# Moving the local pass's inverse square roots from GpSimd to ScalarE and VectorE, with a reordered turn schedule and one shared VectorE link counter

A Trainium2 kernel in raw Bass, reviewed for correctness before it was run.

## The reference

~~~python
import numpy as np
import jax
import jax.numpy as jnp
def _softmax(x, axis=-1):
    return jax.nn.softmax(x, axis=axis)
def _gelu(x):
    return jax.nn.gelu(x, approximate=True)
def _silu(x):
    return jax.nn.silu(x)
def _sigmoid(x):
    return jax.nn.sigmoid(x)
def _layernorm(x, axis=-1, eps=1e-05):
    m = jnp.mean(x, axis=axis, keepdims=True)
    v = jnp.var(x, axis=axis, keepdims=True)
    return (x - m) / jnp.sqrt(v + eps)
def _scatter_add(tgt, idx, src, axis=0):
    return tgt.at[idx].add(src)
def _segment_sum(src, seg, n):
    return jax.ops.segment_sum(src, seg, n)
kernel_name = 'mk_gnn_resnorm_d2_gnn_r64_321876'
def setup_inputs(seed: int=0):
    np.random.seed(seed)
    _w = jnp.asarray
    def _rec_inputs():
        import jax
        import jax.numpy as jnp
        _gk = jax.random.key(seed)
        x = -0.000202 + 1 * jax.random.normal(jax.random.fold_in(_gk, 1), (50000, 128), jnp.float32)
        src = jax.random.randint(jax.random.fold_in(_gk, 2), (25000,), 0, 50000, jnp.int32)
        dst = jnp.minimum((50000 * jax.random.uniform(jax.random.fold_in(_gk, 3), (25000,)) ** 2.0).astype(jnp.int32), 49999)
        _o = jnp.argsort(dst, stable=True)
        src = src[_o]
        dst = dst[_o]
        edge_attr_32 = 0.000196303 + 1.00016 * jax.random.normal(jax.random.fold_in(_gk, 11), (25000, 32), jnp.float32)
        return (x, src, dst, edge_attr_32)
    x, src, dst, edge_attr_32 = _rec_inputs()
    def _L0_gnn_setup():
        import jax, jax.numpy as jnp
        import numpy as np
        N_NODES = 50000
        N_EDGES = 12500
        NINP = 128
        D2 = 2 * NINP
        EPS = 1e-12
        def _l2norm(x):
            n = jnp.sqrt(jnp.sum(x * x, axis=-1, keepdims=True))
            return x / jnp.maximum(n, EPS)
        def _gcn_conv(x, W, b, src, dst, dinv):
            h = x @ W
            norm = dinv[src] * dinv[dst]
            agg = jax.ops.segment_sum(h[src] * norm[:, None], dst, num_segments=x.shape[0])
            agg = agg + (dinv * dinv)[:, None] * h
            return agg + b
        key = jax.random.key(seed)
        ks = jax.random.split(key, 11)
        s1 = 1.0 / np.sqrt(NINP)
        s2 = 1.0 / np.sqrt(D2)
        return {'node_embedding': jax.random.normal(ks[0], (N_NODES, NINP), jnp.float32), 'edge_index': jax.random.randint(ks[1], (2, N_EDGES), 0, N_NODES, dtype=jnp.int64), 'W1': jax.random.normal(ks[2], (NINP, D2), jnp.float32) * s1, 'b1': jnp.zeros((D2,), jnp.float32), 'Wf1': jax.random.normal(ks[3], (D2, D2), jnp.float32) * s2, 'bf1': jnp.zeros((D2,), jnp.float32), 'Wf2': jax.random.normal(ks[4], (D2, D2), jnp.float32) * s2, 'bf2': jnp.zeros((D2,), jnp.float32), 'W2': jax.random.normal(ks[5], (D2, NINP), jnp.float32) * s2, 'b2': jnp.zeros((NINP,), jnp.float32)}
    _L0_gnn_all = _L0_gnn_setup()
    _L0_gnn_in = {k: v for k, v in _L0_gnn_all.items() if k in ('W1', 'b1', 'Wf1', 'bf1', 'Wf2', 'bf2', 'W2', 'b2')}
    del _L0_gnn_all
    def _L1_gnn_setup():
        import jax, jax.numpy as jnp
        import numpy as np
        N, E = (50000, 12500)
        D_IN, HID, H, C, E_DIM = (128, 128, 4, 32, 32)
        key = jax.random.key(seed)
        ks = jax.random.split(key, 16)
        def lin(k, fan_in, fan_out):
            return jax.random.normal(k, (fan_in, fan_out), jnp.float32) / np.sqrt(fan_in)
        return {'x': jax.random.normal(ks[0], (N, D_IN), jnp.float32), 'edge_index': jax.random.randint(ks[1], (2, E), 0, N, jnp.int32), 'edge_attr': jax.random.normal(ks[2], (E, E_DIM), jnp.float32), 'Wq': lin(ks[3], D_IN, HID), 'bq': jnp.zeros((HID,), jnp.float32), 'Wk': lin(ks[4], D_IN, HID), 'bk': jnp.zeros((HID,), jnp.float32), 'Wv': lin(ks[5], D_IN, HID), 'bv': jnp.zeros((HID,), jnp.float32), 'We': lin(ks[6], E_DIM, HID), 'Wskip': lin(ks[7], D_IN, HID), 'bskip': jnp.zeros((HID,), jnp.float32), 'W1': lin(ks[8], HID, HID), 'b1': jnp.zeros((HID,), jnp.float32), 'W2': lin(ks[9], HID, HID), 'b2': jnp.zeros((HID,), jnp.float32)}
    _L1_gnn_all = _L1_gnn_setup()
    _L1_gnn_in = {k: v for k, v in _L1_gnn_all.items() if k in ('Wq', 'bq', 'Wk', 'bk', 'Wv', 'bv', 'We', 'Wskip', 'bskip', 'W1', 'b1', 'W2', 'b2')}
    del _L1_gnn_all
    return {'x': x, 'src': src, 'dst': dst, 'edge_attr_32': edge_attr_32, 'L0_gnn_W1': _L0_gnn_in['W1'], 'L0_gnn_b1': _L0_gnn_in['b1'], 'L0_gnn_Wf1': _L0_gnn_in['Wf1'], 'L0_gnn_bf1': _L0_gnn_in['bf1'], 'L0_gnn_Wf2': _L0_gnn_in['Wf2'], 'L0_gnn_bf2': _L0_gnn_in['bf2'], 'L0_gnn_W2': _L0_gnn_in['W2'], 'L0_gnn_b2': _L0_gnn_in['b2'], 'L1_gnn_Wq': _L1_gnn_in['Wq'], 'L1_gnn_bq': _L1_gnn_in['bq'], 'L1_gnn_Wk': _L1_gnn_in['Wk'], 'L1_gnn_bk': _L1_gnn_in['bk'], 'L1_gnn_Wv': _L1_gnn_in['Wv'], 'L1_gnn_bv': _L1_gnn_in['bv'], 'L1_gnn_We': _L1_gnn_in['We'], 'L1_gnn_Wskip': _L1_gnn_in['Wskip'], 'L1_gnn_bskip': _L1_gnn_in['bskip'], 'L1_gnn_W1': _L1_gnn_in['W1'], 'L1_gnn_b1': _L1_gnn_in['b1'], 'L1_gnn_W2': _L1_gnn_in['W2'], 'L1_gnn_b2': _L1_gnn_in['b2']}
def reference(x, src, dst, edge_attr_32, L0_gnn_W1, L0_gnn_b1, L0_gnn_Wf1, L0_gnn_bf1, L0_gnn_Wf2, L0_gnn_bf2, L0_gnn_W2, L0_gnn_b2, L1_gnn_Wq, L1_gnn_bq, L1_gnn_Wk, L1_gnn_bk, L1_gnn_Wv, L1_gnn_bv, L1_gnn_We, L1_gnn_Wskip, L1_gnn_bskip, L1_gnn_W1, L1_gnn_b1, L1_gnn_W2, L1_gnn_b2):
    import jax
    import jax.numpy as jnp
    def _L0_gnn_ref(node_embedding, edge_index, W1, b1, Wf1, bf1, Wf2, bf2, W2, b2):
        import jax, jax.numpy as jnp
        import numpy as np
        N_NODES = 50000
        N_EDGES = 12500
        NINP = 128
        D2 = 2 * NINP
        EPS = 1e-12
        def _l2norm(x):
            n = jnp.sqrt(jnp.sum(x * x, axis=-1, keepdims=True))
            return x / jnp.maximum(n, EPS)
        def _gcn_conv(x, W, b, src, dst, dinv):
            h = x @ W
            norm = dinv[src] * dinv[dst]
            agg = jax.ops.segment_sum(h[src] * norm[:, None], dst, num_segments=x.shape[0])
            agg = agg + (dinv * dinv)[:, None] * h
            return agg + b
        src, dst = (edge_index[0], edge_index[1])
        n = node_embedding.shape[0]
        deg = jax.ops.segment_sum(jnp.ones(src.shape[0], node_embedding.dtype), dst, num_segments=n) + 1.0
        dinv = jax.lax.rsqrt(deg)
        x = _gcn_conv(node_embedding, W1, b1, src, dst, dinv)
        x = _l2norm(x)
        def f(z):
            z1 = _gcn_conv(z, Wf1, bf1, src, dst, dinv)
            z1 = _l2norm(z1)
            return _gcn_conv(z1, Wf2, bf2, src, dst, dinv) + z
        k1 = f(x)
        k2 = f(x + 0.5 * k1)
        k3 = f(x + 0.5 * k2)
        k4 = f(x + k3)
        x = x + (k1 + 2.0 * k2 + 2.0 * k3 + k4) / 6.0
        return _gcn_conv(x, W2, b2, src, dst, dinv)
    def _L1_gnn_ref(x, edge_index, edge_attr, Wq, bq, Wk, bk, Wv, bv, We, Wskip, bskip, W1, b1, W2, b2):
        import jax, jax.numpy as jnp
        import numpy as np
        N, E = (50000, 12500)
        D_IN, HID, H, C, E_DIM = (128, 128, 4, 32, 32)
        src, dst = (edge_index[0], edge_index[1])
        n = x.shape[0]
        q = (x @ Wq + bq).reshape(n, H, C)
        k = (x @ Wk + bk).reshape(n, H, C)
        v = (x @ Wv + bv).reshape(n, H, C)
        e = (edge_attr @ We).reshape(-1, H, C)
        kj = k[src] + e
        vj = v[src] + e
        alpha = jnp.einsum('ehc,ehc->eh', q[dst], kj) / np.sqrt(C)
        amax = jax.ops.segment_max(alpha, dst, num_segments=n)
        amax = jnp.where(jnp.isfinite(amax), amax, 0.0)
        ex = jnp.exp(alpha - amax[dst])
        denom = jax.ops.segment_sum(ex, dst, num_segments=n)
        alpha = ex / (denom[dst] + 1e-16)
        agg = jax.ops.segment_sum(vj * alpha[:, :, None], dst, num_segments=n)
        out = agg.reshape(n, HID) + (x @ Wskip + bskip)
        h = jax.nn.gelu(out @ W1 + b1, approximate=True)
        h = jax.nn.gelu(h @ W2 + b2, approximate=True)
        return out + h
    edge_index = jnp.stack([src, dst])
    x = _layernorm(x + _L0_gnn_ref(x, edge_index, L0_gnn_W1, L0_gnn_b1, L0_gnn_Wf1, L0_gnn_bf1, L0_gnn_Wf2, L0_gnn_bf2, L0_gnn_W2, L0_gnn_b2), axis=-1)
    x = _layernorm(x + _L1_gnn_ref(x, edge_index, edge_attr_32, L1_gnn_Wq, L1_gnn_bq, L1_gnn_Wk, L1_gnn_bk, L1_gnn_Wv, L1_gnn_bv, L1_gnn_We, L1_gnn_Wskip, L1_gnn_bskip, L1_gnn_W1, L1_gnn_b1, L1_gnn_W2, L1_gnn_b2), axis=-1)
    return x
_drawn_inputs = setup_inputs
def setup_inputs(seed=0):
    import zlib
    import numpy as np
    out = dict(_drawn_inputs(seed))
    spreads = {'L0_gnn_b1': (0.0, 0.364),
     'L0_gnn_bf1': (0.0, 0.1),
     'L0_gnn_bf2': (0.0, 0.1),
     'L0_gnn_b2': (0.0, 0.1),
     'L1_gnn_bq': (0.0, 0.731),
     'L1_gnn_bk': (0.0, 0.8),
     'L1_gnn_bv': (0.0, 0.1),
     'L1_gnn_bskip': (0.0, 0.1),
     'L1_gnn_b1': (0.0, 0.308),
     'L1_gnn_b2': (0.0, 0.1)}
    factors = {}
    for name, (base, spread) in spreads.items():
        noise = np.random.default_rng([zlib.crc32(name.encode()), seed]).standard_normal(out[name].shape)
        drawn = base * np.exp(spread * noise) if base else spread * noise
        out[name] = jnp.asarray(drawn.astype(out[name].dtype))
    for name, factor in factors.items():
        out[name] = (out[name] * factor).astype(out[name].dtype)
    return out
~~~

## The kernel before

This version passed the check below.

Parts that the change does not touch are left out, as marked.

~~~python
import concourse.bass as bass
from concourse import mybir
F32 = mybir.dt.float32
F32R = mybir.dt.float32r
F16 = mybir.dt.float16
I32 = mybir.dt.int32
ALU = mybir.AluOpType
ACT = mybir.ActivationFunctionType
AX = mybir.AxisListType
P = 128
NODES, EDGES = 50000, 25000
D, H2 = 128, 256
HEADS, HC, ED = 4, 32, 32
TE = -(-EDGES // P)
TL = -(-(-(-NODES // P) - TE) // 8) * 8
TN = TE + TL
SLOTS, NPAD = TE * P, TN * P
QUARTER = TN // 4
LATE = 2 * QUARTER
OWN_ISSUED = 9
L2_EPS, LN_EPS, DEN_EPS = 1e-12, 1e-5, 1e-16
NEG = -3.0e38
RK = (0.5, 0.5, 1.0)
# ... lines 24 to 81 left out
ALPHA, BETA, GAMMA = 16.25 / 6, 10.25 / 6, 4 / 6
Y_OF = (0.75, 1.75, 2.75)
C_OF = (0.25, 0.75, 1.75)
SQUARE = (4.0, 2.0, 1.0, 4.0)
BIAS_AT = {"b1": (0, 640), "bf1": (640, 896), "half": (896, 1152), "c0": (1152, 1408), "c1": (1408, 1664),
           "c2": (1664, 1920), "g": (1920, 2048), "b2": (2048, 2176)}
BIASES = 2176
# ... lines 89 to 105 left out
def gnn_kernel(nc, a, out):
    tensors = {}
    def sb(name, shape, dt=F32):
        return nc.alloc_sbuf_tensor(name, list(shape), dt)
    def dram(name, shape, dt=F32):
        return nc.dram_tensor(name, list(shape), dt, kind="Internal").ap()
    class Sems(dict):
        def __missing__(self, name):
            self[name] = nc.alloc_semaphore(name)
            return self[name]
    S = Sems()
# ... lines 117 to 142 left out
    psum = [nc.alloc_psum_tensor(f"bank{i}", [P, 512], F32) for i in range(8)]
    from contextlib import ExitStack
    m = dict(locals(), **tensors)
    with ExitStack() as kept:
        with ExitStack() as weighing:
            def held(name, shape, dt=F32):
                m[name] = weighing.enter_context(nc.sbuf_tensor(name, list(shape), dt, side="right"))
# ... lines 150 to 154 left out
            with ExitStack() as passing:
                def early(name, shape, dt=F32):
                    m[name] = passing.enter_context(nc.sbuf_tensor(name, list(shape), dt))
# ... lines 158 to 165 left out
            m["sums_all"] = kept.enter_context(nc.sbuf_tensor("sums_all", [P, TE, P], F32))
# ... lines 167 to 169 left out
def prepare(nc, a, S, counts, m):
# ... lines 171 to 173 left out
    def sb(name, shape, dt=F32):
        return ctx.enter_context(nc.sbuf_tensor(name, list(shape), dt))
    with ctx:
        src_i, dst_i, dst_f, own_three = (m[n] for n in ("src_i", "dst_i", "dst_f", "own_three"))
        Q = QUARTER
# ... lines 179 to 221 left out
        hot_row = sb("hot_row", [P, 2, 4, P], F16)
        found = sb("found", [P, 2, TN])
        found_turned = sb("found_turned", [Q, 2, 4 * P])
        base_of = sb("base_of", [Q, 2, 4])
        hot_base = sb("hot_base", [Q, 2, 4, TN])
        late = sb("late", [P, LATE])
        pos_rows = sb("pos_rows", [Q, 4, P, 2], I32)
        own_rows = sb("own_rows", [Q, 4, P, 2], I32)
        late_rows = sb("late_rows", [Q, 2, P, 2], I32)
        hot_deg, hot_tile, hot_part = psum[0], psum[1], psum[2]
        turns = TE // 4
        ph = counts.phase(turns, {"hot": 4, "hot_lead": 4, "counted": 4}, ring=2)
        NV = [0]
        with nc.Block() as block:
            @block.sync
            def _(sp):
                sp.dma_start(dst_i[:], a["dst"]).then_inc(S["edges_in"], 16)
                sp.dma_start(next_i[:], a["dst_next"]).then_inc(S["edges_in"], 16)
                sp.dma_start(src_i[:], a["src"]).then_inc(S["edges_in"], 16)
                sp.wait_ge(S["filled"], 1)
                for i, row in enumerate((P - 1, 0)):
                    sp.dma_start(m["last_dst"][0:TE // 2, i:i + 1],
                                 a["dst"][row:row + 1, :].rearrange("o (j i) -> i j o", i=2)[i],
                                 allow_slow_non_contiguous=True).then_inc(S["last_out"], 16)
            @block.gpsimd
# ... lines 247 to 272 left out
            def _(dve):
                def link(ins):
                    NV[0] += 1
                    ins.then_inc(S["linked"], 1)
                    dve.wait_ge(S["linked"], NV[0])
                dve.wait_ge(S["edges_in"], 48)
                dve.wait_ge(S["masks"], 5)
# ... lines 280 to 331 left out
        with nc.Block() as block:
            @block.vector
            def _(dve):
                v = nc.vector
                def link(ins):
                    NV[0] += 1
                    ins.then_inc(S["linked"], 1)
                    dve.wait_ge(S["linked"], NV[0])
                v.tensor_scalar(alone[:], hot_deg[:, 0:TN], 0.0, None, ALU.is_equal).then_inc(S["ranks"], 1)
                v.tensor_scalar(deg[:], hot_deg[:, 0:TN], 1.0, None, ALU.add).then_inc(S["ranks"], 1)
# ... lines 342 to 370 left out
                for j in range(TN // 4):
                    if j >= 2:
                        dve.wait_ge(S["counted"], TE + 4 * (j - 1))
                    v.tensor_tensor(hot_row[:, j % 2, :, :], cols_h[:, 0:P].unsqueeze(1).to_broadcast([P, 4, P]),
                                    rank_lo[:, j * 4:j * 4 + 4].unsqueeze(2).to_broadcast([P, 4, P]), ALU.is_equal
                                    ).then_inc(S["hot"], 1)
                dve.wait_ge(S["root"], 1)
                v.reciprocal(root[:], root[:]).then_inc(S["ranks"], 1)
                dve.wait_ge(S["pos_turned"], 4)
                link(v.tensor_copy(base_of[:, 0, :], psum[4][0:Q, :].rearrange("q (k p) -> q k p", p=P)[:, :, 0]))
# ... lines 381 to 406 left out
            def _(act):
                act.wait_ge(S["ranks"], 2)
                nc.scalar.activation(root[:], deg[:], ACT.Sqrt).then_inc(S["root"], 1)
                act.wait_ge(S["pos_turned"], 12)
                nc.scalar.activation(found_turned[:, 0, :], psum[4][0:Q, :], ACT.Copy).then_inc(S["root"], 1)
                act.wait_ge(S["pos_turned"], 22)
                for rows, c in ((pos_rows, 1), (own_rows, 0)):
# ... lines 414 to 417 left out
            def _(pool):
                g = nc.gpsimd
                n = [0]
                def link(ins):
                    n[0] += 1
                    ins.then_inc(S["keys_linked"], 1)
                    pool.wait_ge(S["keys_linked"], n[0])
                pool.wait_ge(S["ranks"], 3)
# ... lines 426 to 442 left out
                link(g.tensor_scalar(bent[:], bent[:], -0.5, 1.5, ALU.mult, ALU.add))
                g.tensor_tensor(node_dinv[:], bent[:], root[:], ALU.mult).then_inc(S["keys_linked"], 1)
            @block.tensor
            def _(pe):
# ... lines 447 to 472 left out
                pe.wait_ge(S["ranks"], 15)
                pe.wait_ge(S["root"], 2)
                for n in range(2):
                    for k in range(4):
# ... lines 477 to 534 left out
def weights(nc, a, S, counts, m):
    from contextlib import ExitStack
    ctx = ExitStack()
    def sb(name, shape, dt=F32):
        return ctx.enter_context(nc.sbuf_tensor(name, list(shape), dt))
# ... lines 540 to 542 left out
    with ctx:
# ... lines 544 to 562 left out
        with nc.Block() as block:
# ... lines 564 to 607 left out
                nc.scalar.activation(w_first[:, 0:H2], w1[:], ACT.Copy)
                nc.scalar.activation(w_first[:, H2:640], psum[2][:, 0:H2 + D], ACT.Copy)
                nc.scalar.activation(w_mix[:].rearrange("p k n -> p (k n)"), psum[3][:], ACT.Copy)
                nc.scalar.activation(w_close[:].rearrange("p k n -> p (k n)"), psum[4][:, 0:H2], ACT.Copy, scale=GAMMA)
                nc.scalar.activation(part(full, "b1")[:, H2:640], psum[5][:, 0:H2 + D], ACT.Copy)
                nc.scalar.activation(part(full, "bf1"), m["bf1"][:], ACT.Copy)
                nc.scalar.activation(part(full, "half"), m["bf1"][:], ACT.Copy, scale=0.5)
                nc.scalar.activation(part(full, "b2"), b2[:], ACT.Copy).then_inc(S["b_set"], 1)
                act.wait_ge(S["b_set"], 3)
                nc.scalar.activation(high[:], full[:], ACT.Copy).then_inc(S["b_high"], 1)
            @block.vector
            def _(dve):
                n = [0]
                def link(ins):
                    n[0] += 1
                    ins.then_inc(S["w_linked"], 1)
                    dve.wait_ge(S["w_linked"], n[0])
                dve.wait_ge(S["w_in"], 144)
                for wide, col in ((b1_wide, b1_col), (bf2_wide, bf2_col)):
                    last = v.tensor_copy(wide[:], col[:].unsqueeze(2).to_broadcast([P, 2, P]))
                last.then_inc(S["copied"], 1)
                link(v.tensor_copy(is_one[:], ident[:, 1:2]))
                link(v.tensor_tensor(not_one[:], ident[:, 0:1], ident[:, 1:2], ALU.add))
                v.tensor_scalar(m["two_r"][:], ident[:], 0.0, not_one[:], ALU.mult, ALU.add).then_inc(S["w_linked"], 1)
                n[0] += 1
                dve.wait_ge(S["w_linked"], n[0])
                link(v.tensor_scalar(not_one[:], is_one[:], -1.0, 1.0, ALU.mult, ALU.add))
                dve.wait_ge(S["product"], 1)
                link(v.tensor_tensor(cc[:], psum[6][:, 0:H2], m["bf1"][:], ALU.subtract))
                for k in range(3):
                    last = v.tensor_scalar(part(full, f"c{k}"), cc[:], C_OF[k], None, ALU.mult)
                last.then_inc(S["b_set"], 1)
                v.scalar_tensor_tensor(part(full, "g"), psum[6][:, H2:H2 + D], BETA, b2[:], ALU.mult, ALU.add
                                       ).then_inc(S["b_set"], 1)
                dve.wait_ge(S["b_high"], 1)
                link(v.tensor_tensor(rest[:], full[:], high[:].bitcast(F32), ALU.subtract))
                link(v.tensor_scalar(rest[:], rest[:], is_one[:], None, ALU.mult))
                link(v.scalar_tensor_tensor(m["bias_rows"][:], high[:].bitcast(F32), not_one[:], rest[:],
                                            ALU.mult, ALU.add))
def full_product(nc, out, x, w, ks, bias):
# ... lines 648 to 650 left out
def local_pass(nc, a, S, counts, m):
    from contextlib import ExitStack
    ctx = ExitStack()
    def sb(name, shape, dt=F32):
        return ctx.enter_context(nc.sbuf_tensor(name, list(shape), dt))
    pairs = TL // 2
    LAST = 13
# ... lines 658 to 661 left out
    FOUND = 7
    KINDS = 6
# ... lines 664 to 673 left out
    with ctx:
        x_in = sb("lx_in", [P, X_RING, 2, D])
        y = [sb("ly0", [P, Y1_RING, 2, H2])] + [sb(f"ly{i}", [P, 3, 2, H2]) for i in range(1, 4)]
        t = [sb("lt0", [P, T1_RING, 2, H2])] + [sb(f"lt{i}", [P, 3, 2, H2]) for i in range(1, 4)]
        w_sum = sb("lw", [P, W_RING, 2, H2])
        g0 = sb("lg0", [P, G0_RING, 2, D])
        g = sb("lg", [P, 3, 2, D])
        x1 = sb("lx1", [P, 4, 2, D])
        xt0 = sb("lxt0", [P, 2, 2 * P])
        xt = [None] + [sb(f"lxt{c}", [P, 2, H2]) for c in range(1, 5)]
        squares = sb("lsquares", [P, 2, 2, H2])
        ss = sb("lss", [P, 4, 2 * KINDS])
        inv = sb("linv", [P, 4, 2 * KINDS])
        least = sb("lleast", [P, 2 * KINDS])
        neg_half = sb("lneg_half", [P, 2 * KINDS])
        stats = sb("lstats", [P, 2, 2, 6])
        mv = sb("lmv", [P, 4, 2, 2])
        shift = sb("lshift", [P, 2])
        xo = sb("lxo", [P, 4, 2, D])
        rows_i = sb("lrows_i", [P, 2, 2 * P], I32)
        built = sb("lbuilt", [P, 3, 2, P])
        names = (["l_turned%d" % c for c in range(5)] + ["l_copied%d" % c for c in range(5)]
                 + ["l_product%d" % c for c in range(1, 5)] + ["product", "taken"]
                 + ["l_y%d" % r for r in range(1, 4)]
                 + ["l_t%d" % r for r in range(4)] + ["rest_set", "g_taken", "l_g", "x_added", "done", "shifted"])
        st = Steps(counts, {"second": 2 * pairs, **{n: pairs for n in names}})
        outs = [(12, "l_g", m["g_tab"], g, 3), (4, "taken", m["y_tab"][0], y[0], Y1_RING),
# ... lines 701 to 706 left out
        def all_landed(eng, turn):
            if turn >= 0:
                eng.wait_ge(S[f"stored{turn % 4}"], 16 * sum(stores_in(u) for u in range(turn % 4, turn + 1, 4)))
        def norms(turn):
            return any(here(turn, off) for off in (2, 3, 5, 7, 9, 11))
        def norms_upto(turn):
            return sum(norms(u) for u in range(turn + 1))
        Steps(counts, {"squared": 5 * pairs, "clamped": norms_upto(turns - 1), "inverted": norms_upto(turns - 1),
                       "chain": 2 * pairs, "var": pairs, "c_constants": 1,
                       **{f"stored{k}": 16 * sum(stores_in(u) for u in range(k, turns, 4)) for k in range(4)}},
              {"gathered": (32, 4, pairs), "others_in": (16, 2, builds)})
        with nc.Block() as block:
            @block.gpsimd
            def _(pool):
                tables = edge_tables(nc, a, S, m, pool, xo)
                nc.gpsimd.memset(neg_half[:], -0.5)
                nc.gpsimd.memset(ss[:], 1.0).then_inc(S["c_constants"], 1)
                pool.wait_ge(S["c_constants"], 1)
                def invert(turn):
                    if not norms(turn):
                        return
                    pool.wait_ge(S["clamped"], norms_upto(turn))
                    nc.gpsimd.tensor_tensor(inv[:, turn % 4, :], ss[:, turn % 4, :], neg_half[:], ALU.pow
                                            ).then_inc(S["inverted"], 1)
                def gather_x(j):
                    if not 0 <= j < pairs:
                        return
                    if j >= X_RING:
                        pool.wait_ge(S["x_added"], st.at("x_added", j - X_RING + 1))
                    for i in range(2):
                        c = j * 2 + i
                        pool.indirect_dma_start(
                            out=x_in[:, j % X_RING, i, :], out_offset=None, in_=a["x"],
                            in_offset=bass.IndirectOffsetOnAxis(ap=m["local_node"][:, c:c + 1], axis=0)
                        ).then_inc(S[f"gathered{j % 4}"], 16)
                for turn in range(turns):
                    invert(turn - 1)
                    gather_x(turn)
                    for _ in range(FOUND):
                        next(tables, None)
                for _ in tables:
                    pass
            @block.sync
            def _(sp):
                def load_rows(n):
                    if not 0 <= n < builds:
                        return
                    if n >= 2:
                        sp.wait_ge(S["l_built"], n - 1)
# ... lines 756 to 868 left out
            def _(act):
                squared = [0]
                def copy(c, turn, off, bank):
                    j = turn - off
                    if not 0 <= j < pairs:
                        return
                    act.wait_ge(S[f"l_turned{c}"], st.at(f"l_turned{c}", j + 1))
                    if c == 0:
                        if j >= 2:
                            act.wait_ge(S["second"], st.at("second", 2 * j - 2))
                        nc.scalar.activation(xt0[:, j % 2, :], psum[bank][:, 0:H2], ACT.Copy
                                             ).then_inc(S["l_copied0"], 1)
                        return
                    act.wait_ge(S[f"l_product{c}"], st.at(f"l_product{c}", j))
                    nc.scalar.activation(xt[c][:].rearrange("p k n -> p (k n)"), psum[bank][:], ACT.Copy
                                         ).then_inc(S[f"l_copied{c}"], 1)
                def square(turn, kind, off, ready, source, scale):
                    j = turn - off
                    if not 0 <= j < pairs:
                        return
                    act.wait_ge(S[ready], st.at(ready, j + 1))
                    if squared[0] >= 2:
                        act.wait_ge(S["squared"], squared[0] - 1)
                    for i in range(2):
                        at = 2 * kind + i
                        last = nc.scalar.activation(squares[:, squared[0] % 2, i, :], source(j, i), ACT.Square,
                                                    scale=scale, accum_out=ss[:, turn % 4, at:at + 1])
                    last.then_inc(S["squared"], 1)
                    squared[0] += 1
                def normalise(turn):
# ... lines 899 to 902 left out
                    for i in range(2):
                        last = nc.scalar.activation(x1[:, j % 4, i, :], x1[:, j % 4, i, :], ACT.Identity,
                                                    bias=shift[:, i:i + 1],
                                                    scale=inv[:, (turn - 1) % 4, 10 + i:11 + i])
                    last.then_inc(S["done"], 1)
                def first_t(turn):
                    j = turn - 4
                    if not 0 <= j < pairs:
                        return
                    act.wait_ge(S["inverted"], norms_upto(turn - 1))
                    if j >= T1_RING:
                        act.wait_ge(S["l_turned1"], st.at("l_turned1", j - T1_RING + 1))
                        act.wait_ge(S["rest_set"], st.at("rest_set", j - T1_RING + 1))
                    for i in range(2):
                        last = nc.scalar.activation(t[0][:, j % T1_RING, i, :], y[0][:, j % Y1_RING, i, :], ACT.Copy,
                                                    scale=inv[:, (turn - 1) % 4, 2 + i:3 + i])
                    last.then_inc(S["l_t0"], 1)
                def first_g(turn):
                    j = turn - 3
                    if not 0 <= j < pairs:
                        return
                    act.wait_ge(S["inverted"], norms_upto(turn - 1))
                    act.wait_ge(S["second"], st.at("second", 2 * j + 2))
                    if j >= G0_RING:
                        act.wait_ge(S["l_g"], st.at("l_g", j - G0_RING + 1))
                    for i in range(2):
                        last = nc.scalar.activation(g0[:, j % G0_RING, i, :], psum[4][:, i * D:(i + 1) * D], ACT.Copy,
                                                    scale=inv[:, (turn - 1) % 4, i:i + 1])
                    last.then_inc(S["g_taken"], 1)
                def of(tile, ring):
                    return lambda j, i: tile[:, j % ring, i, :]
                act.wait_ge(S["c_constants"], 1)
                for turn in range(turns):
                    all_landed(act, turn - 2)
                    copy(4, turn, 11, 0)
                    copy(1, turn, 5, 1)
                    normalise(turn)
                    first_t(turn)
                    first_g(turn)
                    copy(2, turn, 7, 0)
                    square(turn, 1, 3, "taken", of(y[0], Y1_RING), SQUARE[0])
                    copy(3, turn, 9, 1)
                    square(turn, 2, 5, "l_y1", of(y[1], 3), SQUARE[1])
                    copy(0, turn, 2, 0)
                    square(turn, 3, 7, "l_y2", of(y[2], 3), SQUARE[2])
                    square(turn, 4, 9, "l_y3", of(y[3], 3), SQUARE[3])
                    square(turn, 0, 2, "product", lambda j, i: psum[2][:, i * H2:(i + 1) * H2], 1.0)
            @block.vector
            def _(dve):
                def clamp(turn):
                    if not norms(turn):
                        return
                    dve.wait_ge(S["squared"], squares_upto(turn))
                    if here(turn, 11):
                        dve.wait_ge(S["var"], upto(11, turn))
                    v.tensor_tensor(ss[:, turn % 4, :], ss[:, turn % 4, :], least[:], ALU.max
                                    ).then_inc(S["clamped"], 1)
                def build(n):
                    if not 0 <= n < builds:
                        return
                    dve.wait_ge(S[f"others_in{n % 2}"], 16 * (n // 2 + 1))
                    for i in range(2):
                        last = v.tensor_scalar(built[:, n % 3, i, :], rows_i[:, n % 2, i * P:(i + 1) * P],
                                               m["dst_f"][:, n * 2 + i:n * 2 + i + 1], None, ALU.is_equal)
                    last.then_inc(S["l_built"], 1)
                def close(turn):
                    j = turn - 11
                    if not 0 <= j < pairs:
                        return
                    dve.wait_ge(S["g_taken"], st.at("g_taken", j + 1))
# ... lines 973 to 999 left out
                def variance(turn):
# ... lines 1001 to 1004 left out
                    v.tensor_scalar(ss[:, turn % 4, 10:12], mv[:, j % 4, :, 1], LN_EPS, None, ALU.add
                                    ).then_inc(S["var"], 1)
                def shift_by(turn):
                    j = turn - 12
                    if not 0 <= j < pairs:
                        return
                    dve.wait_ge(S["inverted"], norms_upto(turn - 1))
                    dve.wait_ge(S["done"], st.at("done", j))
                    v.scalar_tensor_tensor(shift[:], mv[:, j % 4, :, 0], -1.0, inv[:, (turn - 1) % 4, 10:12],
                                           ALU.mult, ALU.mult).then_inc(S["shifted"], 1)
                def first_y(turn):
                    j = turn - 3
                    if not 0 <= j < pairs:
                        return
                    dve.wait_ge(S["second"], st.at("second", 2 * j + 1))
                    dve.wait_ge(S["inverted"], norms_upto(turn - 1))
                    for i in range(2):
                        last = v.scalar_tensor_tensor(y[0][:, j % Y1_RING, i, :], psum[3][:, i * H2:(i + 1) * H2],
                                                      inv[:, (turn - 1) % 4, i:i + 1], m["bf1"][:], ALU.mult, ALU.add)
                    last.then_inc(S["taken"], 1)
                def next_y(c, turn, off):
                    j = turn - off
                    if not 0 <= j < pairs:
# ... lines 1028 to 1030 left out
                    v.scalar_tensor_tensor(y[c][:, j % 3, :, :], y[0][:, j % Y1_RING, :, :], Y_OF[c - 1],
                                           psum[4 + c][:].rearrange("p (i n) -> p i n", i=2), ALU.mult, ALU.add
                                           ).then_inc(S[f"l_y{c}"], 1)
                def next_t(c, turn, off):
                    j = turn - off
                    if not 0 <= j < pairs:
                        return
                    dve.wait_ge(S["inverted"], norms_upto(turn - 1))
                    dve.wait_ge(S[f"l_y{c}"], st.at(f"l_y{c}", j + 1))
                    if c < 3:
                        dve.wait_ge(S[f"l_t{c - 1}"], st.at(f"l_t{c - 1}", j + 1))
                        before = t[c - 1][:, j % (T1_RING if c == 1 else 3), :, :]
                    else:
                        dve.wait_ge(S["rest_set"], st.at("rest_set", j + 1))
                        dve.wait_ge(S["l_w2"], j + 1)
                        before = w_sum[:, j % W_RING, :, :]
                    if j >= 3:
                        dve.wait_ge(S[f"l_turned{c + 1}"], st.at(f"l_turned{c + 1}", j - 2))
                    for i in range(2):
                        last = v.scalar_tensor_tensor(t[c][:, j % 3, i, :], y[c][:, j % 3, i, :],
                                                      inv[:, (turn - 1) % 4, 2 * c + 2 + i:2 * c + 3 + i],
                                                      before[:, i, :], ALU.mult, ALU.add)
                    last.then_inc(S[f"l_t{c}"], 1)
                def add_t(turn):
                    j = turn - 6
                    if not 0 <= j < pairs:
                        return
                    dve.wait_ge(S["l_t1"], st.at("l_t1", j + 1))
                    v.tensor_tensor(w_sum[:, j % W_RING, :, :], t[0][:, j % T1_RING, :, :], t[1][:, j % 3, :, :], ALU.add
                                    ).then_inc(S["rest_set"], 1)
                def add_t_again(turn):
                    j = turn - 8
                    if not 0 <= j < pairs:
                        return
                    dve.wait_ge(S["l_t2"], st.at("l_t2", j + 1))
                    dve.wait_ge(S["rest_set"], st.at("rest_set", j + 1))
                    v.scalar_tensor_tensor(w_sum[:, j % W_RING, :, :], t[2][:, j % 3, :, :], 0.75,
                                           w_sum[:, j % W_RING, :, :], ALU.mult, ALU.add).then_inc(S["l_w2"], 1)
                for kind, factor in enumerate((1.0, 16.0, 1.0, 1.0, 16.0)):
                    v.memset(least[:, 2 * kind:2 * kind + 2], factor * L2_EPS ** 2)
                v.memset(least[:, 10:12], 0.0).then_inc(S["l_least"], 1)
                dve.wait_ge(S["l_least"], 1)
                dve.wait_ge(S["c_constants"], 1)
                for turn in range(turns):
                    all_landed(dve, turn - 2)
                    clamp(turn - 1)
                    build(turn - 1)
                    close(turn)
                    first_y(turn)
                    add_x(turn)
                    next_t(1, turn, 6)
                    moments(turn)
                    shift_by(turn)
                    next_y(1, turn, 5)
                    add_t(turn)
                    gather_moments(turn)
                    next_t(2, turn, 8)
                    variance(turn)
                    next_y(2, turn, 7)
                    add_t_again(turn)
                    next_t(3, turn, 10)
                    next_y(3, turn, 9)
def coupled_stages(nc, a, S, counts, m):
    from contextlib import ExitStack
    ctx = ExitStack()
    def sb(name, shape, dt=F32):
        t = ctx.enter_context(nc.sbuf_tensor(name, list(shape), dt))
        m[name] = t
        return t
    with ctx:
        sb("c_own", [P, 4, 2 * H2])
        sb("c_rows", [P, 4, 2 * H2])
        sb("c_degs", [P, 8, 2 * P], F32R)
# ... lines 1104 to 1177 left out
def first_stage(nc, a, S, counts, m):
# ... lines 1179 to 1182 left out
    W = D + 1
# ... lines 1184 to 1193 left out
    with nc.Block() as block:
# ... lines 1195 to 1229 left out
        def _(pool):
            nc.gpsimd.memset(m["c_neg_half"][:], -0.5).then_inc(S["c_constants"], 1)
            nc.gpsimd.memset(degs[:].bitcast(F32), 0.0).then_inc(S["c_constants"], 1)
            pool.wait_ge(S["c_constants"], 3)
            def invert(g):
                pool.wait_ge(S["clamped"], st.at("clamped", g + 1))
                s = 2 * g % 8
                nc.gpsimd.tensor_tensor(inv[:, s:s + 2, :], ss[:, s:s + 2, :], m["c_neg_half"][:], ALU.pow
                                        ).then_inc(S["inverted"], 1)
            for turn in range(pairs + 10):
                if turn < pairs:
# ... lines 1241 to 1294 left out
        def _(act):
            def scale_own(j):
# ... lines 1297 to 1302 left out
                last.then_inc(S["own_scaled"], 1)
            def copy(j):
                act.wait_ge(S["turned"], st.at("turned", j + 1))
                if j >= 8:
                    act.wait_ge(S["second"], st.at("second", 2 * j - 14))
                nc.scalar.activation(xt(j), psum[2 + j % 2][:, 0:2 * P], ACT.Copy).then_inc(S["copied"], 1)
            def square(j):
# ... lines 1310 to 1312 left out
                if j >= 8:
                    act.wait_ge(S["inverted"], st.at("inverted", j // 2 - 3))
                for i in range(2):
                    last = nc.scalar.activation(m["c_squares"][:, i, :], psum[4 + j % 2][:, i * H2:(i + 1) * H2],
# ... lines 1317 to 1319 left out
            def take_g(j):
                act.wait_ge(S["second"], st.at("second", 2 * j + 2))
                act.wait_ge(S["inverted"], st.at("inverted", j // 2 + 1))
                if j >= 8:
                    act.wait_ge(S[st.sem("stored", j)], st.landed("stored", j - 8))
# ... lines 1325 to 1340 left out
        def _(dve):
            v.reciprocal(m["c_root1"][:], dinv[:]).then_inc(S["rows_known"], 1)
            dve.wait_ge(S["rows_known"], 1)
            v.tensor_scalar(m["c_root2"][:], m["c_root1"][:], 2.0, None, ALU.mult)
# ... lines 1345 to 1378 left out
            def clamp(g):
                dve.wait_ge(S["squared"], st.at("squared", 2 * g + 2))
                s = 2 * g % 8
                v.tensor_tensor(ss[:, s:s + 2, :], ss[:, s:s + 2, :],
                                m["c_least1"][:, 4 * g:4 * g + 4].rearrange("p (j i) -> p j i", i=2), ALU.max
                                ).then_inc(S["clamped"], 1)
            def begin_rest(j):
                if j >= 2:
# ... lines 1387 to 1391 left out
            def take(j):
                dve.wait_ge(S["second"], st.at("second", 2 * j + 1))
                dve.wait_ge(S["inverted"], st.at("inverted", j // 2 + 1))
                dve.wait_ge(S["rest_set"], st.at("rest_set", j + 1))
                if j >= 8:
# ... lines 1397 to 1417 left out
def norm_stage(nc, S, counts, m, r):
# ... lines 1419 to 1438 left out
    READY = 7
    with nc.Block() as block:
# ... lines 1441 to 1466 left out
        def _(pool):
            def invert(g):
                pool.wait_ge(S["clamped"], st.at("clamped", g + 1))
                s = 2 * g % 8
                nc.gpsimd.tensor_tensor(inv[:, s:s + 2, :], ss[:, s:s + 2, :], m["c_neg_half"][:], ALU.pow
                                        ).then_inc(S["inverted"], 1)
            for turn in range(pairs + 8):
                if turn < pairs:
# ... lines 1475 to 1496 left out
        def _(act):
            def square(j):
# ... lines 1499 to 1501 left out
                if j >= 8:
                    act.wait_ge(S["inverted"], st.at("inverted", j // 2 - 3))
                for i in range(2):
                    last = nc.scalar.activation(m["c_squares"][:, i, :], two(y, j % 8, H2)[:, i, :], ACT.Square,
                                                scale=root[:, 2 * j + i:2 * j + i + 1], accum_out=ss[:, j % 8, i:i + 1])
                last.then_inc(S["squared"], 1)
            def scale(j):
                act.wait_ge(S["inverted"], st.at("inverted", j // 2 + 1))
                for i in range(2):
                    part = two(y, j % 8, H2)[:, i, :]
# ... lines 1512 to 1537 left out
        def _(dve):
# ... lines 1539 to 1560 left out
            def clamp(g):
                s = 2 * g % 8
                if final:
                    dve.wait_ge(S["chain"], st.at("chain", 2 * (2 * g + 1) + 2))
                    v.tensor_scalar(ss[:, s:s + 2, :], m["c_mv"][:, s:s + 2, :, 1], LN_EPS, None, ALU.add
                                    ).then_inc(S["clamped"], 1)
                    return
                dve.wait_ge(S["squared"], st.at("squared", 2 * g + 2))
                v.tensor_tensor(ss[:, s:s + 2, :], ss[:, s:s + 2, :],
                                least[:, 4 * g:4 * g + 4].rearrange("p (j i) -> p j i", i=2), ALU.max
                                ).then_inc(S["clamped"], 1)
            def add_t(j):
                dve.wait_ge(S["inverted"], st.at("inverted", j // 2 + 1))
                if r == 3:
                    dve.wait_ge(S["rest_set"], st.at("rest_set", 2 * j + 2))
# ... lines 1576 to 1613 left out
            def shift(j):
                dve.wait_ge(S["inverted"], st.at("inverted", j // 2 + 1))
                if j >= 2:
                    dve.wait_ge(S["done"], st.at("done", j - 1))
# ... lines 1618 to 1642 left out
def mix_stage(nc, S, counts, m, r):
# ... lines 1644 to 1658 left out
    with nc.Block() as block:
# ... lines 1660 to 1722 left out
        def _(act):
            def copy(j):
                act.wait_ge(S["turned"], st.at("turned", j + 1))
                if j >= 2:
# ... lines 1727 to 1781 left out
def attention(nc, a, S, counts, m):
    from contextlib import ExitStack
    ctx = ExitStack()
    def sb(name, shape, dt=F32):
        t = ctx.enter_context(nc.sbuf_tensor(name, list(shape), dt))
# ... lines 1787 to 1800 left out
def scores(nc, a, S, counts, m):
    from contextlib import ExitStack
    ctx = ExitStack()
    def sb(name, shape, dt=F32):
        return ctx.enter_context(nc.sbuf_tensor(name, list(shape), dt))
# ... lines 1806 to 1812 left out
    with ctx:
# ... lines 1814 to 1816 left out
        GROUP = 14
        last_all = sb("a_last_all", [P, 2, GROUP, D])
        told = sb("a_told", [P, TE])
        K = 3 * ED + 2
# ... lines 1821 to 1837 left out
        with nc.Block() as block:
# ... lines 1839 to 1882 left out
            def _(pool):
                nc.gpsimd.memset(m["neg_half"][:], -0.5).then_inc(S["a_constants"], 1)
                def gather(j, s):
                    if past(j, 4):
# ... lines 1887 to 1934 left out
            def _(act):
                def copy(j, s):
                    act.wait_ge(S["turned"], ph.at("turned", j))
                    if past(j, 2):
# ... lines 1939 to 2033 left out
def shares_and_finish(nc, a, S, counts, m):
    from contextlib import ExitStack
    ctx = ExitStack()
    def sb(name, shape, dt=F32):
        return ctx.enter_context(nc.sbuf_tensor(name, list(shape), dt))
    far, pairs, half = TL // 2, TE // 2, TE // 2
    BEGIN, BEHIND = 18, 10
# ... lines 2041 to 2068 left out
    with ctx:
# ... lines 2070 to 2099 left out
        with nc.Block() as block:
# ... lines 2101 to 2149 left out
            def _(pool):
                def invert(j):
                    if j % 2 == 0:
                        return
# ... lines 2154 to 2256 left out
            def _(act):
# ... lines 2258 to 2261 left out
                def weight(_):
                    act.wait_ge(S["r_ready"], 10)
                    flat = m["alpha"][:].rearrange("p t h -> p (t h)")
                    nc.scalar.activation(flat, flat, ACT.Exp).then_inc(S["r_exp"], 1)
                def copy(j):
                    act.wait_ge(S["turned"], fp.at("turned", j))
                    if j >= 2:
# ... lines 2269 to 2292 left out
            def _(dve):
                n = [0]
                def link(ins):
                    n[0] += 1
                    ins.then_inc(S["r_linked"], 1)
                    dve.wait_ge(S["r_linked"], n[0])
                def line_copy(_):
# ... lines 2300 to 2395 left out
                def divide(j):
# ... lines 2397 to 2402 left out
                    dve.wait_ge(S["den"], ph.at("den", j, 1))
                    v.reciprocal(den[:, s, :, :], den[:, s, :, :]).then_inc(S["den"], 1)
                    dve.wait_ge(S["den"], ph.at("den", j, 2))
                    v.tensor_tensor(den[:, s, :, :], den[:, s, :, :],
# ... lines 2407 to 2455 left out
def kernel(**inputs):
# ... lines 2457 to 2480 left out
    a = {n[3:]: nc.dram_tensor(n, v.shape, mybir.dt.from_np(v.dtype), kind="ExternalInput").ap()
         for n, v in arrays.items()}
    out = nc.dram_tensor("out_dram", [NODES, D], F32, kind="ExternalOutput").ap()
# ... lines 2484 to 2487 left out
~~~

## The change

The local pass used to get every inverse norm from a GpSimd `ALU.pow`. The new version takes `Sqrt` on the scalar engine, then a reciprocal and one Newton step on the vector engine, so the norm chain no longer crosses to GpSimd and that engine is left to gathers and edge tables. The turn order on both engines is rearranged so that work independent of the inverse fills the wait for the root. The chained vector operations share one `linked` semaphore and one running count across `prepare`, `weights` and `local_pass`, which frees a semaphore for `rooted`.

~~~diff
--- before.py
+++ after.py
@@ -230,9 +230,9 @@
         late_rows = sb("late_rows", [Q, 2, P, 2], I32)
         hot_deg, hot_tile, hot_part = psum[0], psum[1], psum[2]
         turns = TE // 4
         ph = counts.phase(turns, {"hot": 4, "hot_lead": 4, "counted": 4}, ring=2)
-        NV = [0]
+        NV = m["links"] = [0]
         with nc.Block() as block:
             @block.sync
             def _(sp):
                 sp.dma_start(dst_i[:], a["dst"]).then_inc(S["edges_in"], 16)
@@ -616,22 +616,22 @@
                 act.wait_ge(S["b_set"], 3)
                 nc.scalar.activation(high[:], full[:], ACT.Copy).then_inc(S["b_high"], 1)
             @block.vector
             def _(dve):
-                n = [0]
+                n = m["links"]
                 def link(ins):
                     n[0] += 1
-                    ins.then_inc(S["w_linked"], 1)
-                    dve.wait_ge(S["w_linked"], n[0])
+                    ins.then_inc(S["linked"], 1)
+                    dve.wait_ge(S["linked"], n[0])
                 dve.wait_ge(S["w_in"], 144)
                 for wide, col in ((b1_wide, b1_col), (bf2_wide, bf2_col)):
                     last = v.tensor_copy(wide[:], col[:].unsqueeze(2).to_broadcast([P, 2, P]))
                 last.then_inc(S["copied"], 1)
                 link(v.tensor_copy(is_one[:], ident[:, 1:2]))
                 link(v.tensor_tensor(not_one[:], ident[:, 0:1], ident[:, 1:2], ALU.add))
-                v.tensor_scalar(m["two_r"][:], ident[:], 0.0, not_one[:], ALU.mult, ALU.add).then_inc(S["w_linked"], 1)
+                v.tensor_scalar(m["two_r"][:], ident[:], 0.0, not_one[:], ALU.mult, ALU.add).then_inc(S["linked"], 1)
                 n[0] += 1
-                dve.wait_ge(S["w_linked"], n[0])
+                dve.wait_ge(S["linked"], n[0])
                 link(v.tensor_scalar(not_one[:], is_one[:], -1.0, 1.0, ALU.mult, ALU.add))
                 dve.wait_ge(S["product"], 1)
                 link(v.tensor_tensor(cc[:], psum[6][:, 0:H2], m["bf1"][:], ALU.subtract))
                 for k in range(3):
@@ -684,9 +684,10 @@
         squares = sb("lsquares", [P, 2, 2, H2])
         ss = sb("lss", [P, 4, 2 * KINDS])
         inv = sb("linv", [P, 4, 2 * KINDS])
         least = sb("lleast", [P, 2 * KINDS])
-        neg_half = sb("lneg_half", [P, 2 * KINDS])
+        root = sb("lroot", [P, 2, 2 * KINDS])
+        flat_ = sb("lflat", [P, 2, 2 * KINDS])
         stats = sb("lstats", [P, 2, 2, 6])
         mv = sb("lmv", [P, 4, 2, 2])
         shift = sb("lshift", [P, 2])
         xo = sb("lxo", [P, 4, 2, D])
@@ -718,17 +719,10 @@
         with nc.Block() as block:
             @block.gpsimd
             def _(pool):
                 tables = edge_tables(nc, a, S, m, pool, xo)
-                nc.gpsimd.memset(neg_half[:], -0.5)
                 nc.gpsimd.memset(ss[:], 1.0).then_inc(S["c_constants"], 1)
                 pool.wait_ge(S["c_constants"], 1)
-                def invert(turn):
-                    if not norms(turn):
-                        return
-                    pool.wait_ge(S["clamped"], norms_upto(turn))
-                    nc.gpsimd.tensor_tensor(inv[:, turn % 4, :], ss[:, turn % 4, :], neg_half[:], ALU.pow
-                                            ).then_inc(S["inverted"], 1)
                 def gather_x(j):
                     if not 0 <= j < pairs:
                         return
                     if j >= X_RING:
@@ -739,9 +733,8 @@
                             out=x_in[:, j % X_RING, i, :], out_offset=None, in_=a["x"],
                             in_offset=bass.IndirectOffsetOnAxis(ap=m["local_node"][:, c:c + 1], axis=0)
                         ).then_inc(S[f"gathered{j % 4}"], 16)
                 for turn in range(turns):
-                    invert(turn - 1)
                     gather_x(turn)
                     for _ in range(FOUND):
                         next(tables, None)
                 for _ in tables:
@@ -881,8 +874,14 @@
                         return
                     act.wait_ge(S[f"l_product{c}"], st.at(f"l_product{c}", j))
                     nc.scalar.activation(xt[c][:].rearrange("p k n -> p (k n)"), psum[bank][:], ACT.Copy
                                          ).then_inc(S[f"l_copied{c}"], 1)
+                def root_of(turn):
+                    if not norms(turn):
+                        return
+                    act.wait_ge(S["clamped"], norms_upto(turn))
+                    nc.scalar.activation(root[:, turn % 2, :], ss[:, turn % 4, :], ACT.Sqrt
+                                         ).then_inc(S["rooted"], 1)
                 def square(turn, kind, off, ready, source, scale):
                     j = turn - off
                     if not 0 <= j < pairs:
                         return
@@ -933,14 +932,15 @@
                     return lambda j, i: tile[:, j % ring, i, :]
                 act.wait_ge(S["c_constants"], 1)
                 for turn in range(turns):
                     all_landed(act, turn - 2)
+                    root_of(turn - 1)
                     copy(4, turn, 11, 0)
                     copy(1, turn, 5, 1)
+                    copy(2, turn, 7, 0)
                     normalise(turn)
                     first_t(turn)
                     first_g(turn)
-                    copy(2, turn, 7, 0)
                     square(turn, 1, 3, "taken", of(y[0], Y1_RING), SQUARE[0])
                     copy(3, turn, 9, 1)
                     square(turn, 2, 5, "l_y1", of(y[1], 3), SQUARE[1])
                     copy(0, turn, 2, 0)
@@ -948,16 +948,31 @@
                     square(turn, 4, 9, "l_y3", of(y[3], 3), SQUARE[3])
                     square(turn, 0, 2, "product", lambda j, i: psum[2][:, i * H2:(i + 1) * H2], 1.0)
             @block.vector
             def _(dve):
+                n = m["links"]
+                def link(ins):
+                    n[0] += 1
+                    ins.then_inc(S["linked"], 1)
+                    dve.wait_ge(S["linked"], n[0])
                 def clamp(turn):
                     if not norms(turn):
                         return
                     dve.wait_ge(S["squared"], squares_upto(turn))
                     if here(turn, 11):
                         dve.wait_ge(S["var"], upto(11, turn))
                     v.tensor_tensor(ss[:, turn % 4, :], ss[:, turn % 4, :], least[:], ALU.max
                                     ).then_inc(S["clamped"], 1)
+                def invert(turn):
+                    if not norms(turn):
+                        return
+                    r, q, u = root[:, turn % 2, :], flat_[:, turn % 2, :], ss[:, turn % 4, :]
+                    dve.wait_ge(S["rooted"], norms_upto(turn))
+                    link(v.reciprocal(r, r))
+                    link(v.tensor_tensor(q, u, r, ALU.mult))
+                    link(v.scalar_tensor_tensor(q, q, -0.5, r, ALU.mult, ALU.mult))
+                    v.scalar_tensor_tensor(inv[:, turn % 4, :], q, 1.5, r, ALU.add, ALU.mult
+                                           ).then_inc(S["inverted"], 1)
                 def build(n):
                     if not 0 <= n < builds:
                         return
                     dve.wait_ge(S[f"others_in{n % 2}"], 16 * (n // 2 + 1))
@@ -1051,16 +1066,16 @@
                                                       inv[:, (turn - 1) % 4, 2 * c + 2 + i:2 * c + 3 + i],
                                                       before[:, i, :], ALU.mult, ALU.add)
                     last.then_inc(S[f"l_t{c}"], 1)
                 def add_t(turn):
-                    j = turn - 6
+                    j = turn - 7
                     if not 0 <= j < pairs:
                         return
                     dve.wait_ge(S["l_t1"], st.at("l_t1", j + 1))
                     v.tensor_tensor(w_sum[:, j % W_RING, :, :], t[0][:, j % T1_RING, :, :], t[1][:, j % 3, :, :], ALU.add
                                     ).then_inc(S["rest_set"], 1)
                 def add_t_again(turn):
-                    j = turn - 8
+                    j = turn - 9
                     if not 0 <= j < pairs:
                         return
                     dve.wait_ge(S["l_t2"], st.at("l_t2", j + 1))
                     dve.wait_ge(S["rest_set"], st.at("rest_set", j + 1))
@@ -1074,22 +1089,23 @@
                 for turn in range(turns):
                     all_landed(dve, turn - 2)
                     clamp(turn - 1)
                     build(turn - 1)
+                    add_t(turn)
+                    add_t_again(turn)
+                    invert(turn - 1)
+                    shift_by(turn)
+                    first_y(turn)
+                    next_t(1, turn, 6)
+                    next_t(2, turn, 8)
+                    next_t(3, turn, 10)
                     close(turn)
-                    first_y(turn)
                     add_x(turn)
-                    next_t(1, turn, 6)
                     moments(turn)
-                    shift_by(turn)
                     next_y(1, turn, 5)
-                    add_t(turn)
                     gather_moments(turn)
-                    next_t(2, turn, 8)
+                    next_y(2, turn, 7)
                     variance(turn)
-                    next_y(2, turn, 7)
-                    add_t_again(turn)
-                    next_t(3, turn, 10)
                     next_y(3, turn, 9)
 def coupled_stages(nc, a, S, counts, m):
     from contextlib import ExitStack
     ctx = ExitStack()
~~~

## The check

The check is the build for the chip, then a run in the instruction-level simulator with its race detector on. The run must end, and the outputs must be finite and agree with the reference within bounds. The ways it can end:

A. it passes
B. a data race: two accesses to the same memory (SBUF, PSUM or DRAM) that nothing orders, a PSUM bank conflict among them
C. a semaphore race: a wait that different increments can meet, or an increment or clear that is not ordered with a wait and can change what the wait sees
D. deadlock or hang: instructions wait on each other for ever, whether the build finds the cycle, the simulator stops, or the run times out
E. NaN or inf turns up in an output or on the way
F. wrong values: finite, but they differ from the reference by more than the check allows
G. a read of memory that was never written or still holds another tile's data, or an access out of bounds
H. the build refuses the kernel: no space, an operand or instruction that the hardware rules do not allow, or a check of the builder such as low-precision accumulation
I. the chip stops the program with an error

## The review, before the run

**Numerics.** `r = 1/sqrt(u)`, `q = u*r`, `q = -0.5*q*r`, `inv = (q + 1.5)*r` is a correct Newton step for u^-0.5. `ss` starts at 1.0 and is clamped to at least about 1e-24, and the variance column carries `LN_EPS`. No zero reaches the reciprocal.

**`root`, two slots.** ACT writes slot `turn % 2`. DVE reads and rewrites it after `dve.wait_ge(S["rooted"], norms_upto(turn))`. ACT returns to the slot two turns later, having waited for `inverted` in between. `first_g` covers turns 3–102, `first_t` 4–103 and `normalise`, through `shifted`, the tail, so no turn lacks that order. Safe.

**`ss`, `flat_`, `inv`.** DVE's read of `u` follows its own clamp through `clamped` and `rooted`. The three linked operations are waited for, and the fourth raises `inverted`. Four slots of `ss` and `inv` outlast their readers. Safe.

**`linked`.** Only DVE raises it in the visible code, one shared list counts it, and the bare `two_r` increment is counted by `n[0] += 1`. `w_linked` goes and `rooted` comes. `rooted` has no earlier base, so the unbased wait is right. `c_constants` still receives one increment here.

**Moved sums.** `add_t` at 7 and `add_t_again` at 9 still precede `next_t(3)` at 10. `t[1]` and `t[2]`, three deep, are read one turn after writing and replaced at three. `first_t` waits for `rest_set`, which needs `T1_RING >= 3`; that value is not shown but is plausible.

**Deadlock.** `root_of(turn - 1)` needs the DVE clamp, which needs squares ACT finished last turn and, where `here(turn, 11)` holds, `var` from DVE's own last turn. The early `copy(2, ...)` would lock if PE waited for `g_taken` of the same turn before `l_turned2`. The PE body is not shown. The old DVE order put `close` first, which suggests PE does not wait that way.

**Least trusted: GpSimd after `invert` was removed.** Pool's per-turn wait, `pool.wait_ge(S["clamped"], norms_upto(turn))`, is gone. That wait also paced the gathers.

`gather_x(j)` raises `gathered{j % 4}` by 32 through two DMAs, so pairs 0, 4 and 8 share `gathered0`. Previously gather 4 was issued at Pool turn 4, after `clamped` for turn 3. That clamp needed the squares of turn 3, including `product` of pair 1. That product needs PE to have taken gathered pairs 0 and 1 for their transposes. So the consumer's wait for gather 0 was always past before gather 4 could raise the same semaphore. Four semaphores matched this lag.

Now the only visible wait is `if j >= X_RING: pool.wait_ge(S["x_added"], ...)`. `x_in` is held until `add_x`, about eleven turns after the gather. In the old schedule a ring shorter than about 11 would have locked Pool against DVE. `X_RING` must therefore be well above 4.

Pool can therefore issue gathers 0, 4 and 8 with no visible wait ordering them after the consumer's wait. If no other wait comes between, a wait for 32 on `gathered0` can be met by 16 from one DMA of pair 0 and 16 from one of pair 4, or by partial counts. The Trainium skill's page "DMA: Bandwidth & Descriptors" warns of exactly this: two DMAs in flight on one semaphore let the count fill early, and queue order does not order completion. After the first ring the `x_added` wait trails by `X_RING`, so the overlap likely continues.

The body of `edge_tables` is not shown; its steps between gathers are assumed here not to restore the order. They would spread the gathers in time, but a happens-before checker does not count time. The other DMA rings (`stored{k}` with `all_landed`, `others_in{n % 2}` with `l_built`) keep one round in flight per semaphore, which suggests the checker demands it.

The same early increments could also surface as a read of an unlanded `x_in` slot, but the semaphore fault should be reported first.

Chances: A 18%, B 6%, C 57%, D 11%, E 1%, F 2%, G 2%, H 2%, I 1%.

Forecast: C

## The result

The version failed with a semaphore race.

~~~text
SemaphoreRace: Pool (I-4398) increments semaphore 123:gathered0 from 704 to 720 and is not ordered after PE (I-13769)'s wait for it >= 704, which can be met by Pool (I-4283) (incremented it to 688), Pool (I-4286) (incremented it to 704) and also by Pool (I-4286) (incremented it to 704) and this update: on hardware the wait may pass after either.
~~~

## The repair

A later version passed the same check. Against the failing version:

~~~diff
--- before.py
+++ after.py
@@ -719,18 +719,20 @@
         with nc.Block() as block:
             @block.gpsimd
             def _(pool):
                 tables = edge_tables(nc, a, S, m, pool, xo)
                 nc.gpsimd.memset(ss[:], 1.0).then_inc(S["c_constants"], 1)
                 pool.wait_ge(S["c_constants"], 1)
                 def gather_x(j):
                     if not 0 <= j < pairs:
                         return
+                    if j >= 4:
+                        pool.wait_ge(S["l_turned0"], st.at("l_turned0", j - 3))
                     if j >= X_RING:
                         pool.wait_ge(S["x_added"], st.at("x_added", j - X_RING + 1))
                     for i in range(2):
                         c = j * 2 + i
                         pool.indirect_dma_start(
                             out=x_in[:, j % X_RING, i, :], out_offset=None, in_=a["x"],
                             in_offset=bass.IndirectOffsetOnAxis(ap=m["local_node"][:, c:c + 1], axis=0)
                         ).then_inc(S[f"gathered{j % 4}"], 16)
                 for turn in range(turns):
~~~

## Why

**The fault.** Pool gathers `x` pair by pair. `gather_x(j)` issues two indirect DMAs into `x_in[:, j % X_RING, i, :]`, and each one ends in `.then_inc(S[f"gathered{j % 4}"], 16)`. A pair raises its semaphore by 32, and pairs j and j + 4 share one of the four semaphores.

The race detector needs the gathers of pair j + 4 to be kept apart from the increments that PE's wait for pair j counts; coming after that wait does it. Otherwise increments of the later pair can stand in for missing ones of the earlier pair.

**What ordered them before.** No line in `gather_x` did it. The order came from the call `invert(turn - 1)` in Pool's loop, which stood just before `gather_x(turn)`. It contained `pool.wait_ge(S["clamped"], norms_upto(turn))`.

At Pool turn j that call waited for the clamp of turn j - 1. The clamp waits for `squared` up to that turn. Those squares include `square(turn, 0, 2, "product", ...)`, which at turn j - 1 reads the product of pair j - 3. That product needs pair j - 3 transposed, so PE was already past its waits for pair j - 3 and the pairs before it. Pair j - 4 was covered with one pair to spare.

The change moved the inverse to ScalarE and VectorE and deleted `invert` from Pool, and that wait went with it. The only wait left in `gather_x` is the `x_added` one, which trails by `X_RING`. The race shows that it trails too far to order a distance of four.

**The message in numbers.** PE waits for `gathered0` to reach 704, which is 672 + 32. The intended increments are those of Pool I-4283 (to 688) and I-4286 (to 704). Pool I-4398 then raises it from 704 to 720, and nothing orders that after PE's wait.

If I-4283's DMA finishes last, I-4286 and I-4398 also give 672 + 16 + 16 = 704. The wait would then pass while one of the pair's own gathers is outstanding.

**The repair.** It adds two lines to `gather_x`:

`if j >= 4:`
`pool.wait_ge(S["l_turned0"], st.at("l_turned0", j - 3))`

The count j - 3 covers pairs 0 to j - 4. PE turns pair j - 4 after its wait for that pair's gathers, so pair j can only raise the semaphore once the wait is past. This is a cure: it is a real wait on the consumer, so one pair at a time is in flight per semaphore, and the value 704 has one meaning again. It names the dependency directly instead of borrowing it from the norm chain. The version with it passed.

The new lines for `rooted`, the Newton step, the shared `linked` counter, and the moves of `add_t`, `add_t_again` and `copy(2, ...)` are not part of this. The repair leaves them alone.

**Not settled.** 704 is 22 × 32. TL is 200, so there are 100 pairs, and `gathered0` rises by 25 × 32 = 800 in this pass. If the semaphore starts the pass at zero, the wait is for pair 84 and the offending update belongs to pair 88. The starting value and the value of `X_RING` are not in the printed code. Neither is the body of `edge_tables`, so why the report falls at 704 and not at another round stays open.

## On a chip

It can do harm: PE's wait could pass while one of the pair's own gathers has not landed, and the transposes would then read old bytes of that `x_in` slot. The Trainium skill's page "DMA: Bandwidth & Descriptors" says that two DMAs in flight on one semaphore can fill each other's count, with stale reads seen on trn2 in one test program. Here an early gather would have to lag behind one issued four turns later, so how often it would strike is unknown; not run.

## The review in hindsight

The forecast was right, in letter and in cause. The deciding step was to treat the deleted `pool.wait_ge(S["clamped"], norms_upto(turn))` as a wait that "also paced the gathers". The review then followed it back through `clamped`, `squared` and `product` to PE's wait for the gathered pair. It narrowed one escape by arguing that `X_RING` must be well above four, because the old schedule would otherwise have locked, so gathers 4 and 8 had no `x_added` wait before them.

The example "16 from one DMA of pair 0 and 16 from one of pair 4" has the same shape as the tool's second way to reach 704. Only the round differs. The review had no way to fix the round, and it did not need it. One step rests on unseen code: that the `edge_tables` steps do not restore the order. The report at 704 bears out the race for that round.

## What to carry to other kernels

When work moves off an engine, list every wait that leaves with it and ask what else on that engine was ordered by it. In a ring of DMA semaphores, each reuse must be ordered, by a direct wait or through other waits, after the previous round has landed, as it is after the consumer's wait one semaphore round earlier; a direct wait does not vanish when unrelated work moves. The wait that protects the buffer may not serve when the buffer ring is longer than the semaphore ring. Check it by asking whether an increment of the next round can meet the wait of this round.
